# Shortening the attention/router software pipeline by one step: shared-bank schedule and per-engine instruction order

A Trainium2 kernel in raw Bass, reviewed for correctness before it was run.

## The reference

~~~python
import numpy as np
import jax
import jax.numpy as jnp
def _softmax(x, axis=-1):
    return jax.nn.softmax(x, axis=axis)
def _gelu(x):
    return jax.nn.gelu(x, approximate=True)
def _silu(x):
    return jax.nn.silu(x)
def _sigmoid(x):
    return jax.nn.sigmoid(x)
def _layernorm(x, axis=-1, eps=1e-05):
    m = jnp.mean(x, axis=axis, keepdims=True)
    v = jnp.var(x, axis=axis, keepdims=True)
    return (x - m) / jnp.sqrt(v + eps)
def _scatter_add(tgt, idx, src, axis=0):
    return tgt.at[idx].add(src)
def _segment_sum(src, seg, n):
    return jax.ops.segment_sum(src, seg, n)
kernel_name = 'mk_seq_preln_d1_jaxref_r8_246a9d'
def setup_inputs(seed: int=0):
    np.random.seed(seed)
    _w = jnp.asarray
    def _L0_attn_setup():
        import jax, jax.numpy as jnp
        import numpy as np
        import math
        N_HEAD = 16
        N_EMBD = 256
        key = jax.random.key(seed)
        k1, k2, k3, k4, k5 = jax.random.split(key, 5)
        B, T, C = (4, 256, N_EMBD)
        x = jax.random.normal(k1, (B, T, C), dtype=jnp.float32)
        s_attn = 1.0 / math.sqrt(C)
        w_attn = jax.random.normal(k2, (C, 3 * C), dtype=jnp.float32) * s_attn
        b_attn = jnp.zeros((3 * C,), dtype=jnp.float32)
        w_proj = jax.random.normal(k3, (C, C), dtype=jnp.float32) * s_attn
        b_proj = jnp.zeros((C,), dtype=jnp.float32)
        return {'x': x, 'w_attn': w_attn, 'b_attn': b_attn, 'w_proj': w_proj, 'b_proj': b_proj}
    _L0_attn_in = _L0_attn_setup()
    def _L0_ffn_setup():
        import jax, jax.numpy as jnp
        import numpy as np
        B, S, D = (1, 128, 256)
        E, K, F = (64, 8, 96)
        C = 32
        def _moe(x, router_w, w1, v1, w2):
            T = x.shape[0]
            logits = x @ router_w.T
            probs = jax.nn.softmax(logits, axis=-1)
            wts, idx = jax.lax.top_k(probs, K)
            wts = wts / jnp.sum(wts, axis=-1, keepdims=True)
            R = T * K
            e_flat = idx.reshape(-1)
            tok = jnp.arange(R) // K
            order = jnp.argsort(e_flat)
            e_s, tok_s = (e_flat[order], tok[order])
            w_s = wts.reshape(-1)[order]
            counts = jnp.bincount(e_flat, length=E)
            starts = jnp.cumsum(counts) - counts
            pos = jnp.arange(R) - starts[e_s]
            valid = pos < C
            pos_c = jnp.minimum(pos, C - 1)
            xg = jnp.zeros((E, C, D), x.dtype).at[e_s, pos_c].add(jnp.where(valid[:, None], x[tok_s], 0.0))
            h = jax.nn.silu(jnp.einsum('ecd,efd->ecf', xg, w1)) * jnp.einsum('ecd,efd->ecf', xg, v1)
            y = jnp.einsum('ecf,efd->ecd', h, w2)
            yr = y[e_s, pos_c] * jnp.where(valid, w_s, 0.0)[:, None]
            return jnp.zeros((T, D), x.dtype).at[tok_s].add(yr)
        key = jax.random.key(seed)
        k0, k1, k2, k3, k4 = jax.random.split(key, 5)
        return {'hidden_states': jax.random.normal(k0, (B, S, D), jnp.float32), 'router_w': jax.random.normal(k1, (E, D), jnp.float32) * 0.02, 'w1': jax.random.normal(k2, (E, F, D), jnp.float32) * 0.02, 'v1': jax.random.normal(k3, (E, F, D), jnp.float32) * 0.02, 'w2': jax.random.normal(k4, (E, F, D), jnp.float32) * 0.02}
    _L0_ffn_in = _L0_ffn_setup()
    _d = {'L0_attn_x': _L0_attn_in['x'], 'L0_attn_w_attn': _L0_attn_in['w_attn'], 'L0_attn_b_attn': _L0_attn_in['b_attn'], 'L0_attn_w_proj': _L0_attn_in['w_proj'], 'L0_attn_b_proj': _L0_attn_in['b_proj'], 'L0_ffn_router_w': _L0_ffn_in['router_w'], 'L0_ffn_w1': _L0_ffn_in['w1'], 'L0_ffn_v1': _L0_ffn_in['v1'], 'L0_ffn_w2': _L0_ffn_in['w2']}
    _x0 = _d['L0_attn_x']
    _d['L0_attn_x'] = jax.random.normal(jax.random.fold_in(jax.random.key(seed), 1), (4, 256, 256), dtype=_x0.dtype)
    del _x0
    return _d
def reference(L0_attn_x, L0_attn_w_attn, L0_attn_b_attn, L0_attn_w_proj, L0_attn_b_proj, L0_ffn_router_w, L0_ffn_w1, L0_ffn_v1, L0_ffn_w2):
    def _L0_attn_ref(x, w_attn, b_attn, w_proj, b_proj):
        import jax, jax.numpy as jnp
        import numpy as np
        import math
        N_HEAD = 16
        N_EMBD = 256
        B, T, C = x.shape
        H = N_HEAD
        D = C // H
        qkv = x @ w_attn + b_attn
        q, k, v = jnp.split(qkv, 3, axis=2)
        q = q.reshape(B, T, H, D).transpose(0, 2, 1, 3)
        k = k.reshape(B, T, H, D).transpose(0, 2, 1, 3)
        v = v.reshape(B, T, H, D).transpose(0, 2, 1, 3)
        scale = 1.0 / math.sqrt(D)
        att = jnp.einsum('bhqd,bhkd->bhqk', q, k) * scale
        causal = jnp.tril(jnp.ones((T, T), dtype=bool))
        att = jnp.where(causal[None, None], att, -jnp.inf)
        att = jax.nn.softmax(att.astype(jnp.float32), axis=-1).astype(att.dtype)
        y = jnp.einsum('bhqk,bhkd->bhqd', att, v)
        y = y.transpose(0, 2, 1, 3).reshape(B, T, C)
        return y @ w_proj + b_proj
    def _L0_ffn_ref(hidden_states, router_w, w1, v1, w2):
        import jax, jax.numpy as jnp
        import numpy as np
        B, S, D = (1, 128, 256)
        E, K, F = (64, 8, 96)
        C = 32
        def _moe(x, router_w, w1, v1, w2):
            T = x.shape[0]
            logits = x @ router_w.T
            probs = jax.nn.softmax(logits, axis=-1)
            wts, idx = jax.lax.top_k(probs, K)
            wts = wts / jnp.sum(wts, axis=-1, keepdims=True)
            R = T * K
            e_flat = idx.reshape(-1)
            tok = jnp.arange(R) // K
            order = jnp.argsort(e_flat)
            e_s, tok_s = (e_flat[order], tok[order])
            w_s = wts.reshape(-1)[order]
            counts = jnp.bincount(e_flat, length=E)
            starts = jnp.cumsum(counts) - counts
            pos = jnp.arange(R) - starts[e_s]
            valid = pos < C
            pos_c = jnp.minimum(pos, C - 1)
            xg = jnp.zeros((E, C, D), x.dtype).at[e_s, pos_c].add(jnp.where(valid[:, None], x[tok_s], 0.0))
            h = jax.nn.silu(jnp.einsum('ecd,efd->ecf', xg, w1)) * jnp.einsum('ecd,efd->ecf', xg, v1)
            y = jnp.einsum('ecf,efd->ecd', h, w2)
            yr = y[e_s, pos_c] * jnp.where(valid, w_s, 0.0)[:, None]
            return jnp.zeros((T, D), x.dtype).at[tok_s].add(yr)
        b, s, d = hidden_states.shape
        x = hidden_states.transpose(1, 0, 2).reshape(s * b, d)
        out = _moe(x, router_w, w1, v1, w2)
        return out.reshape(s, b, d).transpose(1, 0, 2)
    x = L0_attn_x
    x = x + _L0_attn_ref(_layernorm(x, axis=-1), L0_attn_w_attn, L0_attn_b_attn, L0_attn_w_proj, L0_attn_b_proj)
    x = x + _L0_ffn_ref(_layernorm(x, axis=-1), L0_ffn_router_w, L0_ffn_w1, L0_ffn_v1, L0_ffn_w2)
    return x
_drawn_inputs = setup_inputs
def setup_inputs(seed=0):
    import zlib
    import numpy as np
    out = dict(_drawn_inputs(seed))
    spreads = {'L0_attn_b_attn': (0.0, 0.1), 'L0_attn_b_proj': (0.0, 0.1)}
    factors = {'L0_ffn_router_w': 8.0, 'L0_ffn_w1': 8.0, 'L0_ffn_v1': 8.0, 'L0_ffn_w2': 8.0}
    for name, (base, spread) in spreads.items():
        noise = np.random.default_rng([zlib.crc32(name.encode()), seed]).standard_normal(out[name].shape)
        drawn = base * np.exp(spread * noise) if base else spread * noise
        out[name] = jnp.asarray(drawn.astype(out[name].dtype))
    for name, factor in factors.items():
        out[name] = (out[name] * factor).astype(out[name].dtype)
    return out
~~~

## The kernel before

This version passed the check below.

Parts that the change does not touch are left out, as marked.

~~~python
from contextlib import ExitStack
import concourse.bass as bass
from concourse import mybir
F32 = mybir.dt.float32
BF16 = mybir.dt.bfloat16
F16 = mybir.dt.float16
U32 = mybir.dt.uint32
ALU = mybir.AluOpType
ACT = mybir.ActivationFunctionType
AX = mybir.AxisListType
P = 128
B, T, C = 4, 256, 256
H, D = 16, 16
E, TOPK, F, CAP = 64, 8, 96, 32
KC = C // P
HT = T // P
NT = B * HT
HG = 8
NU = B * H // HG
PARTS = [(0, 0), (0, 1), (1, 0), (1, 1), (0, 2), (2, 0)]
KP = D * len(PARTS)
EPS = 1e-5
SCALE = D ** -0.5
MASKED = -1e30
EG = P // CAP
NG = E // EG
ROW = C + E
NTOK = B * T
W2S = 9
PIECES = 6
STP = 3
WARM_UP = 13
LAST_STEP = 2 * (B - 1) + 8
N_PACK = 1 + len(PARTS) + sum(pq > pk for pq, pk in PARTS)
ATTN_CONSTS = 6
MOE_CONSTS = 5
SPREAD = [2, 3, 0]
def misc_schedule():
    use = {}
    for s in range(LAST_STEP + 1):
        for b in range(B):
            if s == 2 * b + 7:
                use["logits", b] = len(use)
        if 1 <= s <= NU:
            use["negmax", s - 1] = len(use)
        for b in range(B):
            if s == 2 * b + 5:
                use["proj", b] = len(use)
        for b in range(B):
            if s == 2 * b + 6:
                use["xt", b] = len(use)
    return use
def build(nc, x, wqk, bqk, wv, bv, wproj, bproj, rwt, w13, w2, out):
    with ExitStack() as ctx:
        ent = ctx.enter_context
        def sb(name, shape, dt):
            return ent(nc.sbuf_tensor(name, shape, dt))
        def sem(name):
            return ent(nc.semaphore(name))
        x_sb = sb("x_sb", [P, NT, C], F32)
        rows = sb("rows", [P, NT, ROW], F32)
        id32 = sb("id32", [P, P], F32)
        id16 = sb("id16", [P, P], BF16)
        causal = sb("causal", [P, P], BF16)
        before = sb("before", [P, 7, P], BF16)
        ones = sb("ones", [P, 4 * P], BF16)
        spread = sb("spread", [E, NG, P], BF16)
        tokid = sb("tokid", [P, NTOK], F16)
        w_proj = sb("w_proj", [P, KC, C], F32)
        w_rt = sb("w_rt", [P, KC, E], F32)
        b_v = sb("b_v", [P, C], F32)
        b_proj = sb("b_proj", [P, C], F32)
        b_qk = sb("b_qk", [P, 4], F32)
        stats = sb("stats", [P, B, HT, 6], F32)
        mv = sb("mv", [P, B, HT, 2], F32)
# ... lines 76 to 85 left out
        m8 = sb("m8", [P, NT, 8], F32)
        negm = sb("negm", [P, HT], F32)
        wsum = sb("wsum", [P, HT], F32)
        wrec = sb("wrec", [P, HT], F32)
        lg = sb("lg", [P, HT, E], F32)
        lr = sb("lr", [P, HT, E], F32)
        ee = sb("ee", [P, HT, E], F32)
        nm = sb("nm", [P, 2, HT, HG], F32)
        nmp = sb("nmp", [P, 2, HT, 2, HG], BF16)
# ... lines 95 to 126 left out
        pt_at = at[0]
        pt = place("pt", [P, 2 * STP, 1024], F32)
        xn = nc.alloc_sbuf_tensor_at("xn", [P, B, HT, C], F32, offset=pt_at)
        a_at = at[0]
# ... lines 131 to 161 left out
        xrow = nc.dram_tensor("xrow", [NTOK, ROW], F32, kind="Internal").ap()
        ps = [ent(nc.psum_tensor(f"pair{n}", [P, 1024], F32)) for n in range(4)]
# ... lines 164 to 172 left out
        qk_ps, v_ps = sem("qk_ps"), sem("v_ps")
        h_ready, r_ready, m_ready, l_ready, v_ready = (sem("h_ready"), sem("r_ready"), sem("m_ready"),
                                                       sem("l_ready"), sem("v_ready"))
        packed = [sem(f"packed{b}") for b in range(B)]
        xb_ready = sem("xb_ready")
        s_ps, max_done = sem("s_ps"), sem("max_done")
# ... lines 179 to 183 left out
        var2_ready, rstd2_ready, xn2_ready = sem("var2_ready"), sem("rstd2_ready"), sem("xn2_ready")
        negm_ready, e_ready, sel_ready, rows_ready = (sem("negm_ready"), sem("e_ready"), sem("sel_ready"),
                                                      sem("rows_ready"))
        rows_out = [sem(f"rows_out{b}") for b in range(B)]
# ... lines 188 to 200 left out
        MISC = misc_schedule()
        misc = bank(7)
        N_SMALL = 4 * 16
# ... lines 204 to 207 left out
        def _(sp):
# ... lines 209 to 225 left out
            sp.wait_ge(ones_ready, 1)
            for b in range(B):
                sp.dma_start(pack[b][KP:KP + 2, :, 1, :, :].rearrange("r h g t -> r h (g t)"),
                             ones[0:2 * HG, :]).then_inc(packed[b], 16)
            for b in range(B):
                pair = spl[:, b % 2, :, :]
                for n, (pq, pk) in enumerate(PARTS):
                    if n == 0:
                        sp.wait_ge(h_ready, 4 * (b + 1))
                    if n == 1:
                        sp.wait_ge(m_ready, b + 1)
                    if n == 4:
                        sp.wait_ge(l_ready, b + 1)
                    dst = pack[b][n * D:(n + 1) * D, :, :, :, :]
                    iq, ik = 2 * pq, 2 * pk + 1
                    if ik > iq:
                        sp.dma_start(dst.rearrange("d h a g t -> d h (a g t)"),
                                     pair[:, iq:ik + 1:ik - iq, :]).then_inc(packed[b], 16)
                    else:
                        sp.dma_start(dst[:, :, 0, :, :].rearrange("d h g t -> d h (g t)"),
                                     pair[:, iq, :]).then_inc(packed[b], 16)
                        sp.dma_start(dst[:, :, 1, :, :].rearrange("d h g t -> d h (g t)"),
                                     pair[:, ik, :]).then_inc(packed[b], 16)
                if b < 3:
                    load_w13(b)
            for b in range(B):
                sp.wait_ge(packed[b], 16 * N_PACK)
            sp.wait_ge(l_ready, B)
            sp.wait_ge(v_ready, 4 * B)
            late = list(range(3, 8))
            for s in range(1, LAST_STEP + 2):
                if s <= NU:
                    u = s - 1
                    sp.wait_ge(misc_free, MISC["negmax", u] + 1)
                    sp.dma_start(pack[u // 2][KP:KP + 2, :, 0, u % 2, :], nmt[:, u % 2, :])\
                      .then_inc(negrow_in[u % 2], 16)
                if late:
                    load_w13(late.pop(0))
                    if not late:
                        load_w2(0)
                for b in range(B):
                    if s == 2 * b + 4:
                        sp.wait_ge(st_ps, STP * (2 * b + 2))
                        load_w13(8 + 2 * b)
                        load_w13(9 + 2 * b)
                        load_w2(1 + b)
                    if s == 2 * b + 9:
                        sp.wait_ge(rows_ready, b + 1)
                        sp.dma_start(xrow.rearrange("(h s b) c -> b s h c", b=B, h=HT)[b],
                                     rows[:, b::B, :]).then_inc(rows_out[b], 16)
                if s == LAST_STEP:
                    sp.wait_ge(pv_ps, NU)
                    for n in range(5, W2S):
                        load_w2(n)
            for g in range(W2S, NG):
                sp.wait_ge(down_ps, g - W2S + 1)
                load_w2(g)
            for n in range(B):
                sp.wait_ge(fin_ready, n + 1)
                for t in range(2 * n, 2 * n + 2):
                    b, half = t % B, t // B
                    sp.dma_start(out[b, half * P:(half + 1) * P, :], x_sb[:, t, :]).then_inc(out_done, 16)
            sp.wait_ge(out_done, 16 * NT)
        @block.gpsimd
        def _(pool):
            steps = [0]
            def link(ins):
                steps[0] += 1
                ins.then_inc(pool_step, 1)
                pool.wait_ge(pool_step, steps[0])
            link(pool.memset(id32[:, :], 0.0))
            pool.affine_select(out=id32[:, :], in_=id32[:, :], compare_op=ALU.not_equal, fill=1.0, base=0,
# ... lines 298 to 307 left out
            for b in range(B):
                pool.wait_ge(m_ready, b + 1)
                if b >= 2:
                    pool.wait_ge(packed[b - 2], 16 * N_PACK)
                pool.tensor_tensor(out=spl[:, b % 2, 4:6, :].rearrange("p a n -> p (a n)"),
                                   in0=res[:, b % 2, :, :].rearrange("p m t -> p (m t)"),
                                   in1=spl[:, b % 2, 2:4, :].rearrange("p a n -> p (a n)"),
                                   op=ALU.subtract).then_inc(l_ready, 1)
                if b == 0:
                    pow_rstd(B - 1, var_ready, rstd_ready)
# ... lines 318 to 338 left out
            pool.affine_select(out=before[:, 3:7, :], in_=before[:, 3:7, :], compare_op=ALU.is_ge, fill=0.0, base=0,
                               pattern=[[0, 4], [1, P]], channel_multiplier=-1).then_inc(moe_const, 1)
            def causal_zero(n):
                pool.wait_ge(exp_done, n + 1)
                buf, j = n % (2 * STP), n % STP
                v = pt[:, buf, :].rearrange("p (h t) -> p h t", t=T if j < 2 else P)[:, :, 0:P]
                pool.affine_select(out=v, in_=v, compare_op=ALU.is_ge, fill=0.0, base=0,
                                   pattern=[[0, 4 if j < 2 else 8], [1, P]], channel_multiplier=-1)\
                    .then_inc(causal_done, 1)
            def moe_consts(part):
                if part == 0:
                    link(pool.memset(spread[:, :, :], 0.0))
                    pool.affine_select(out=spread[:, :, :].rearrange("e g (q c) -> e g q c", q=EG),
                                       in_=spread[:, :, :].rearrange("e g (q c) -> e g q c", q=EG),
                                       compare_op=ALU.not_equal, fill=1.0, base=0,
                                       pattern=[[-EG, NG], [-1, EG], [0, CAP]], channel_multiplier=1)\
                        .then_inc(moe_const, 1)
                elif part == 1:
                    pool.iota(tokid[:, :].rearrange("p (h b s) -> p h b s", h=HT, b=B),
                              pattern=[[P * B, HT], [1, B], [B, P]], base=0, channel_multiplier=0,
                              allow_small_or_imprecise_dtypes=True).then_inc(moe_const, 1)
                elif part == 2:
                    link(pool.memset(eq4[:, :], 1.0))
                    link(pool.affine_select(out=eq4[:, :], in_=eq4[:, :], compare_op=ALU.is_ge, fill=0.0, base=0,
                                            pattern=[[-CAP, EG]], channel_multiplier=1))
                    link(pool.affine_select(out=eq4[:, :], in_=eq4[:, :], compare_op=ALU.is_ge, fill=0.0,
                                            base=CAP - 1, pattern=[[CAP, EG]], channel_multiplier=-1))
                    link(pool.iota(pc[:, :], pattern=[[-CAP, EG]], base=0, channel_multiplier=1,
                                   allow_small_or_imprecise_dtypes=True))
                    pool.tensor_tensor(out=pc[:, :], in0=pc[:, :], in1=eq4[:, :], op=ALU.mult)\
                        .then_inc(moe_const, 1)
            for s in range(LAST_STEP + 1):
                if 2 <= s < NU + 2:
                    for j in range(STP):
                        causal_zero(STP * (s - 2) + j)
                if s < 3:
                    moe_consts(s)
                for b in range(B):
                    if s == 2 * b + 5:
                        pow_rstd(b, var2_ready, rstd2_ready)
            def gather(g):
                if g % 4 == 0:
                    pool.wait_ge(tok_ready, g // 4 + 1)
                if g == 0:
                    for b in range(B):
                        pool.wait_ge(rows_out[b], 16)
                if g >= 4:
                    pool.wait_ge(xg_ps, g - 3)
                    pool.wait_ge(gate_ready, g - 3)
                pool.indirect_dma_start(out=grow[:, g % 4, :], out_offset=None, in_=xrow,
                                        in_offset=bass.IndirectOffsetOnAxis(ap=tok_i[:, g:g + 1], axis=0))\
                    .then_inc(row_in[g % 4], 16)
            for g in range(NG):
                gather(g)
        @block.scalar
        def _(act):
            def copy_xt(b):
                act.wait_ge(xt_ps, b + 1)
                if b >= 2:
                    act.wait_ge(v_ps, b - 1)
                act.activation(xnt[:, b % 2, :, :].rearrange("p k t -> p (k t)"), bank(b % 2),
                               ACT.Copy).then_inc(xt_ready, 1)
            copy_xt(0)
            act.wait_ge(scaled, 2)
            for b in range(B):
                act.wait_ge(qk_ps, b + 1)
                if b >= 2:
                    act.wait_ge(packed[b - 2], 16 * N_PACK)
                for m in range(4):
                    act.activation(spl[:, b % 2, m // 2, (m % 2) * T:(m % 2 + 1) * T],
                                   ps[1 + b % 2][:, m * T:(m + 1) * T], ACT.Identity,
                                   bias=b_qk[:, m:m + 1]).then_inc(h_ready, 1)
                if b + 1 < B:
                    copy_xt(b + 1)
                act.wait_ge(r_ready, 4 * (b + 1))
                act.activation(spl[:, b % 2, 2:4, :].rearrange("p a n -> p (a n)"),
                               res[:, b % 2, :, :].rearrange("p m t -> p (m t)"), ACT.Copy).then_inc(m_ready, 1)
            def exp_piece(n):
                act.wait_ge(st_ps, n + 1)
                if n >= 2 * STP:
                    act.wait_ge(pv_ps, n // STP - 1)
                act.activation(pt[:, n % (2 * STP), :], ps[1 + n % 2][:, :], ACT.Exp).then_inc(exp_done, 1)
            for s in range(LAST_STEP + 1):
                for b in range(B):
                    if s == 2 * b + 8:
                        act.wait_ge(negm_ready, b + 1)
                        for t in range(HT):
                            act.activation(ee[:, t, :], lg[:, t, :], ACT.Exp,
                                           bias=negm[:, t:t + 1]).then_inc(e_ready, 1)
                for b in range(B):
                    if s == 2 * b + 7:
                        act.wait_ge(misc_ps, MISC["logits", b] + 1)
                        if b:
                            act.wait_ge(sel_ready, b)
                            act.wait_ge(e_ready, HT * b)
                        act.activation(lg[:, :, :].rearrange("p t e -> p (t e)"), misc[:, 0:HT * E],
                                       ACT.Copy).then_inc(misc_free, 1)
                if 2 <= s < NU + 2:
                    exp_piece(STP * (s - 2))
                if 1 <= s <= NU:
                    u = s - 1
                    act.wait_ge(misc_ps, MISC["negmax", u] + 1)
                    if u >= 2:
                        act.wait_ge(negrow_in[u % 2], 16 * (u // 2))
                    act.activation(nmt[:, u % 2, :], misc[0:2 * HG, 0:P].bitcast(BF16), ACT.Copy)\
                        .then_inc(misc_free, 1)
                if 2 <= s < NU + 2:
                    exp_piece(STP * (s - 2) + 1)
                    exp_piece(STP * (s - 2) + 2)
                for b in range(B):
                    if s == 2 * b + 6:
                        act.wait_ge(misc_ps, MISC["xt", b] + 1)
                        act.activation(xt2[:, :, :].rearrange("p k t -> p (k t)"), misc[:, :],
                                       ACT.Copy).then_inc(misc_free, 1)
            act.wait_ge(slotc_ready, 1)
            for g in range(1, NG, 2):
                act.wait_ge(spread_ps, g + 1)
                if g > 1:
                    act.wait_ge(count_act, g // 2)
                act.activation(junk[:, 1, :], ps[SPREAD[g % 3]][:, :], ACT.Sign, bias=slot_c[:, 1:2], scale=-1.0,
                               accum_out=tok_n[:, g:g + 1]).then_inc(count_act, 1)
            for g in range(NG):
                act.wait_ge(up_ps, g + 1)
                if g:
                    act.wait_ge(hh_ready, g)
                act.activation(sil[:, :], bank(5)[:, 0:F], ACT.Silu).then_inc(sil_ready, 1)
                act.wait_ge(ht_ps, g + 1)
                if g >= 2:
                    act.wait_ge(down_ps, g - 1)
                act.activation(ht[:, g % 2, :], bank(6)[0:F, 0:P], ACT.Copy).then_inc(ht_ready, 1)
                act.wait_ge(down_ps, g + 1)
                act.wait_ge(gate_ready, g + 1)
                if g >= 2:
                    act.wait_ge(comb_ps, g - 1)
                act.activation(y3[:, g % 2, 0, :], bank(7)[:, 0:C], ACT.Copy,
                               scale=gate[:, g:g + 1]).then_inc(yh_ready, 1)
        @block.tensor
        def _(pe):
# ... lines 477 to 498 left out
            def v(b):
                if b == 0:
                    pe.wait_ge(wv_in, 16)
                if b >= 2:
                    pe.wait_ge(v_ready, 4 * (b - 1))
                for t in range(HT):
                    for k in range(KC):
# ... lines 506 to 508 left out
            pe.wait_ge(ones_ready, 1)
            for n in range(WARM_UP):
                pe.matmul(bank(7), ones[:, 0:P], ones[:, :], start=True, stop=True)
            transpose_x(0)
            for b in range(B):
# ... lines 514 to 516 left out
                v(b)
            def scores(u, p):
                b, g, n = u // 2, u % 2, PIECES * u + p
                if n == 0:
                    pe.wait_ge(attn_const, ATTN_CONSTS)
                    pe.wait_ge(xt_ready, B)
                if p == 0 and g == 0:
                    pe.wait_ge(packed[b], 16 * N_PACK)
                if n >= 2:
                    pe.wait_ge(max_done, n - 1)
# ... lines 527 to 529 left out
                pe.matmul(o[:, :, w - P:w], id16[:, :], causal[:, :].unsqueeze(1).to_broadcast([P, nh, P]),
                          start=True, stop=False, skip_group_check=True)
                for h in range(nh):
                    mm = pe.matmul(o[:, h, :], q_of(b, g, h0 + h, qt * P, (qt + 1) * P, KP),
                                   k_of(b, g, h0 + h, 0, w, KP), start=False, stop=(h == nh - 1),
                                   skip_group_check=True)
                mm.then_inc(s_ps, 1)
            def negmax(u):
# ... lines 538 to 544 left out
            def misc_wait(kind, n):
                if MISC[kind, n]:
                    pe.wait_ge(misc_free, MISC[kind, n])
                else:
                    pe.wait_ge(v_ready, 4 * B)
            def scores_t(u, j):
                b, g, n = u // 2, u % 2, STP * u + j
                if j == 0:
                    pe.wait_ge(negrow_in[u % 2], 16 * (u // 2 + 1))
# ... lines 554 to 559 left out
                if j < 2:
                    for h in range(4):
                        mm = pe.matmul(o[:, h * T:(h + 1) * T], k_of(b, g, 4 * j + h, 0, P, KP + 2),
                                       q_of(b, g, 4 * j + h, 0, T, KP + 2), start=True, stop=True)
                else:
                    for h in range(HG):
                        mm = pe.matmul(o[:, h * P:(h + 1) * P], k_of(b, g, h, P, T, KP + 2),
                                       q_of(b, g, h, P, T, KP + 2), start=True, stop=True)
                mm.then_inc(st_ps, 1)
            def pv(u, sums):
                b, g = u // 2, u % 2
                if not sums:
                    pe.wait_ge(causal_done, STP * (u + 1))
                    if u == 0:
                        pe.wait_ge(v_ready, 4 * B)
                    else:
                        pe.wait_ge(yt_ready, u)
                c0 = T if sums else 0
                for par in range(2):
                    for kt in range(HT):
                        for q in range(4):
                            h = 2 * q + par
                            w = oz[:, par, :] if sums else vz[:, kt * B + b, HG * g + h, :]
                            buf = STP * u + (h // 4 if kt == 0 else 2)
                            n = T if kt == 0 else P
                            hh0 = (h % 4 if kt == 0 else h) * n
                            mm = pe.matmul(bank(6)[32 * q:32 * q + 32, c0 + kt * P:c0 + T], w,
                                           pt[:, buf % (2 * STP), hh0:hh0 + n],
                                           start=(par == 0 and kt == 0 and not sums), stop=(par == 1 and kt == 1),
                                           skip_group_check=True)
                if sums:
                    mm.then_inc(pv_ps, 1)
            def project(b):
                pe.wait_ge(yt_ready, 2 * b + 2)
                misc_wait("proj", b)
                for t in range(HT):
                    for k in range(KC):
                        mm = pe.matmul(misc[:, t * C:(t + 1) * C], y_t[:, b % 2, k, t * P:(t + 1) * P],
                                       w_proj[:, k, :], start=(k == 0), stop=(k == KC - 1))
                mm.then_inc(misc_ps, 1)
            def transpose_xn2(b):
                pe.wait_ge(xn2_ready, HT * (b + 1))
                misc_wait("xt", b)
                for t in range(HT):
                    for k in range(KC):
                        mm = pe.transpose(misc[:, k * T + t * P:k * T + (t + 1) * P],
                                          rows[:, t * B + b, k * P:(k + 1) * P], id32[:, :])
                mm.then_inc(misc_ps, 1)
            def logits(b):
                misc_wait("logits", b)
                for t in range(HT):
                    for k in range(KC):
                        mm = pe.matmul(misc[:, t * E:(t + 1) * E], xt2[:, k, t * P:(t + 1) * P], w_rt[:, k, :],
                                       start=(k == 0), stop=(k == KC - 1))
                mm.then_inc(misc_ps, 1)
            for s in range(LAST_STEP + 1):
                live = s < NU
                if live:
                    scores(s, 0)
                    scores(s, 1)
                for b in range(B):
                    if s == 2 * b + 7:
                        logits(b)
                if 2 <= s < NU + 2:
                    scores_t(s - 2, 0)
                if 1 <= s <= NU:
                    negmax(s - 1)
                if live:
                    scores(s, 2)
                if 3 <= s < NU + 3:
                    pv(s - 3, False)
                if live:
                    scores(s, 3)
                for b in range(B):
                    if s == 2 * b + 5:
                        project(b)
                if 2 <= s < NU + 2:
                    scores_t(s - 2, 1)
                if live:
                    scores(s, 4)
                if 3 <= s < NU + 3:
                    pv(s - 3, True)
                if live:
                    scores(s, 5)
                for b in range(B):
                    if s == 2 * b + 6:
                        transpose_xn2(b)
                if 2 <= s < NU + 2:
                    scores_t(s - 2, 2)
            pe.wait_ge(sel_ready, B)
            pe.wait_ge(moe_const, MOE_CONSTS)
            pe.wait_ge(exp_done, STP * NU)
            for half in range(HT):
                srcs = [(t, ones[:, :]) for t in range(B * half)]
                srcs += [(half * B + b, before[:, 3 - b:7 - b, :].rearrange("p a t -> p (a t)")) for b in range(B)]
                for n, (t, r) in enumerate(srcs):
                    mm = pe.matmul(bank(2 + half)[0:E, :], sel[:, t, :], r, start=(n == 0), stop=(n == len(srcs) - 1))
                mm.then_inc(cum_ps, 1)
            pe.wait_ge(cumc_ready, HT)
            pe.wait_ge(misc_free, len(MISC))
            for g in range(NG):
                if g >= 3:
                    if (g - 3) % 2 == 0:
                        pe.wait_ge(count_dve, (g - 3) // 2 + 1)
                    else:
                        pe.wait_ge(count_act, (g - 3) // 2 + 1)
                for half in range(HT):
                    mm = pe.matmul(ps[SPREAD[g % 3]][:, half * 512:(half + 1) * 512], spread[:, g, :],
                                   cumc[:, half * 512:(half + 1) * 512], start=True, stop=True)
                mm.then_inc(spread_ps, 1)
            pe.wait_ge(count_dve, NG // 2)
            pe.wait_ge(count_act, NG // 2)
            def transpose_rows(g):
                pe.wait_ge(row_in[g % 4], 16 * (g // 4 + 1))
                if g:
# ... lines 675 to 678 left out
            def combine(g, n):
# ... lines 680 to 686 left out
                for t in range(NT):
                    mm = pe.matmul(bank(t // 2)[:, (t % 2) * C:(t % 2 + 1) * C], onehot[:, g % 2, t * P:(t + 1) * P],
                                   y3[:, g % 2, n, :], start=(g == 0 and n == 0 and t % 2 == 0),
                                   stop=(g == NG - 1 and n == 2), skip_group_check=True)
                    if n == 2 and (t == NT - 1 or (g == NG - 1 and t % 2)):
                        mm.then_inc(comb_ps, 1)
            transpose_rows(0)
            for g in range(NG + 1):
# ... lines 695 to 716 left out
                if g < NG:
# ... lines 718 to 721 left out
                    for q in range(EG):
                        mm = pe.matmul(bank(7)[q * CAP:(q + 1) * CAP, 0:C], ht[:, g % 2, q * CAP:(q + 1) * CAP],
                                       w2_sb[g % W2S][:, q, :], start=True, stop=True)
                    mm.then_inc(down_ps, 1)
                if g:
                    combine(g - 1, 2)
        @block.vector
        def _(dve):
# ... lines 730 to 763 left out
            for b in range(B):
                if b >= 2:
                    dve.wait_ge(l_ready, b - 1)
                for m in range(4):
                    dve.wait_ge(h_ready, 4 * b + 2 * (m // 2) + 2)
# ... lines 769 to 776 left out
                for t in range(HT):
                    for par in range(2):
                        pv_in = bank(6 + b % 2)[:, t * C:(t + 1) * C].rearrange("p (h a d) -> p h a d", a=2, d=D)
                        bias = b_v[:, :].rearrange("p (h a d) -> p h a d", a=2, d=D)
                        dve.tensor_tensor(vz[:, t * B + b, par::2, par * D:(par + 1) * D], pv_in[:, :, par, :],
                                          bias[:, :, par, :], ALU.add).then_inc(v_ready, 1)
                if b == 0:
                    moments1(3)
                    norm1(3)
            def row_max(u, p):
                n = PIECES * u + p
                dve.wait_ge(s_ps, n + 1)
                w, qt = (P, 0) if p < 2 else (T, 1)
                h0, nh = (4 * p, 4) if p < 2 else (2 * (p - 2), 2)
                dve.tensor_reduce(nm[:, u % 2, qt, h0:h0 + nh], bank(p % 2).rearrange("q (h k) -> q h k", k=w),
                                  AX.X, ALU.max, negate=True).then_inc(max_done, 1)
            def negmax_parts(u):
                dve.wait_ge(max_done, PIECES * (u + 1))
                if u >= 2:
                    dve.wait_ge(misc_ps, MISC["negmax", u - 2] + 1)
                link(dve.tensor_copy(nmp[:, u % 2, :, 0, :], nm[:, u % 2, :, :]))
                dve.tensor_tensor(nmp[:, u % 2, :, 1, :], nm[:, u % 2, :, :], nmp[:, u % 2, :, 0, :],
                                  ALU.subtract).then_inc(nmp_ready, 1)
            def normalise(u):
                b, g = u // 2, u % 2
                dve.wait_ge(pv_ps, u + 1)
                if b >= 2 and g == 0:
                    dve.wait_ge(misc_ps, MISC["proj", b - 2] + 1)
                link(dve.reciprocal(rden[:, :], bank(6)[:, T:2 * T]))
                dve.tensor_tensor(y_t[:, b % 2, g, :], bank(6)[:, 0:T], rden[:, :], ALU.mult).then_inc(yt_ready, 1)
            def residual_norm2(b):
                dve.wait_ge(misc_ps, MISC["proj", b] + 1)
                dve.wait_ge(xb_ready, HT * (b + 1))
                dve.tensor_tensor(x_sb[:, b::B, :], misc.rearrange("p (t c) -> p t c", t=HT), x_sb[:, b::B, :],
                                  ALU.add).then_inc(misc_free, 1)
                dve.wait_ge(misc_free, MISC["proj", b] + 1)
                moments(b).then_inc(var2_ready, 1)
                dve.wait_ge(rstd2_ready, b + 1)
                for t in range(HT):
                    dve.tensor_scalar(rows[:, t * B + b, 0:C], x_sb[:, t * B + b, :], mv[:, b, t, 0:1],
                                      rstd[:, b, t:t + 1], ALU.subtract, ALU.mult).then_inc(xn2_ready, 1)
            def choose(b):
                dve.wait_ge(misc_free, MISC["logits", b] + 1)
                for t in range(HT):
                    link(dve.max(m8[:, t, :], lg[:, t, :]))
                    link(dve.match_replace(lr[:, t, :], m8[:, t, :], lg[:, t, :], -3.0e38))
                if b:
                    dve.wait_ge(e_ready, HT * b)
                dve.tensor_scalar(negm[:, :], m8[:, 0:HT, 0], -1.0, None, ALU.mult).then_inc(negm_ready, 1)
                dve.tensor_tensor(sel[:, b::B, :], lr[:, :, :], lg[:, :, :], ALU.not_equal).then_inc(sel_ready, 1)
            def expert_weights(b):
                dve.wait_ge(e_ready, HT * (b + 1))
                dve.wait_ge(sel_ready, b + 1)
                link(dve.tensor_tensor(lr[:, :, :], ee[:, :, :], sel[:, b::B, :], ALU.mult))
                link(dve.tensor_reduce(wsum[:, :], lr[:, :, :], AX.X, ALU.add))
                link(dve.reciprocal(wrec[:, :], wsum[:, :]))
                for t in range(HT):
                    ins = dve.tensor_scalar(rows[:, t * B + b, C:ROW], lr[:, t, :], wrec[:, t:t + 1], None, ALU.mult)
                    if t == HT - 1:
                        ins.then_inc(rows_ready, 1)
                    else:
                        link(ins)
            for s in range(LAST_STEP + 1):
                if s < NU:
                    for p in range(PIECES):
                        row_max(s, p)
                    negmax_parts(s)
                if 3 <= s < NU + 3:
                    normalise(s - 3)
                for b in range(B):
                    if s == 2 * b + 8:
                        expert_weights(b)
                for b in range(B):
                    if s == 2 * b + 5:
                        residual_norm2(b)
                    if s == 2 * b + 7:
                        choose(b)
            dve.wait_ge(moe_const, MOE_CONSTS)
            link(dve.tensor_reduce(slot_c[:, 0:1], pc[:, :], AX.X, ALU.add))
            dve.tensor_scalar(slot_c[:, 1:2], slot_c[:, 0:1], 0.5, None, ALU.add).then_inc(slotc_ready, 1)
            dve.wait_ge(pv_ps, NU)
            for half in range(HT):
                dve.wait_ge(cum_ps, half + 1)
                dve.tensor_scalar(cumc[:, half * 512:(half + 1) * 512], bank(2 + half)[0:E, :], 2.0 * CAP, None,
                                  ALU.min).then_inc(cumc_ready, 1)
            for g in range(0, NG, 2):
                dve.wait_ge(spread_ps, g + 1)
                if g:
                    dve.wait_ge(count_dve, g // 2)
                dve.tensor_scalar(junk[:, 0, :], ps[SPREAD[g % 3]][:, :], slot_c[:, 0:1], 0.0, ALU.is_le, ALU.add,
                                  accum_out=tok_n[:, g:g + 1]).then_inc(count_dve, 1)
                if g % 4 == 2:
                    dve.wait_ge(count_act, g // 2 + 1)
                    dve.wait_ge(count_dve, g // 2 + 1)
                    odd = tok_n[:, g - 1:g + 2:2]
                    link(dve.tensor_scalar(odd, odd, 0.5, NTOK / 2, ALU.mult, ALU.add))
                    dve.tensor_scalar(tok_i[:, g - 2:g + 2], tok_n[:, g - 2:g + 2], NTOK - 1.0, None, ALU.min)\
                        .then_inc(tok_ready, 1)
            def take_rows(g):
                dve.wait_ge(row_in[g % 4], 16 * (g // 4 + 1))
                link(dve.tensor_tensor(g4[:, :], grow[:, g % 4, C + EG * g:C + EG * (g + 1)], eq4[:, :], ALU.mult))
                dve.tensor_reduce(gate[:, g:g + 1], g4[:, :], AX.X, ALU.add).then_inc(gate_ready, 1)
# ... lines 879 to 909 left out
_INS = ["x", "wqk", "bqk", "wv", "bv", "wproj", "bproj", "rwt", "w13", "w2"]
def kernel(L0_attn_x, L0_attn_w_attn, L0_attn_b_attn, L0_attn_w_proj, L0_attn_b_proj, L0_ffn_router_w, L0_ffn_w1,
# ... lines 912 to 929 left out
    args = [nc.dram_tensor(f"in_{n}", host[n].shape, mybir.dt.from_np(host[n].dtype), kind="ExternalInput").ap()
            for n in _INS]
    out = nc.dram_tensor("out_0", (B, T, C), F32, kind="ExternalOutput").ap()
# ... lines 933 to 936 left out
~~~

## The change

The change pulls the post-attention work of each batch element forward. Projection, residual, second layernorm and transpose all run in step 2b+5, router logits, expert choice and exponentials in step 2b+6, and expert weights in step 2b+7, so the main loop needs one step fewer. `misc_schedule` and the loops of all five engines are reordered to match, with DVE's row maxima spread around the residual, norm and normalise work and the Pool's rstd placed after the first causal mask. SP issues the first negative-max row before it waits for all packing, and two warm-up matmuls are dropped.

~~~diff
--- before.py
+++ after.py
@@ -28,27 +28,26 @@
 NTOK = B * T
 W2S = 9
 PIECES = 6
 STP = 3
-WARM_UP = 13
-LAST_STEP = 2 * (B - 1) + 8
+WARM_UP = 11
+LAST_STEP = 2 * (B - 1) + 7
 N_PACK = 1 + len(PARTS) + sum(pq > pk for pq, pk in PARTS)
 ATTN_CONSTS = 6
 MOE_CONSTS = 5
 SPREAD = [2, 3, 0]
 def misc_schedule():
     use = {}
     for s in range(LAST_STEP + 1):
         for b in range(B):
-            if s == 2 * b + 7:
+            if s == 2 * b + 6:
                 use["logits", b] = len(use)
+            if s == 2 * b + 5:
+                use["proj", b] = len(use)
         if 1 <= s <= NU:
             use["negmax", s - 1] = len(use)
         for b in range(B):
             if s == 2 * b + 5:
-                use["proj", b] = len(use)
-        for b in range(B):
-            if s == 2 * b + 6:
                 use["xt", b] = len(use)
     return use
 def build(nc, x, wqk, bqk, wv, bv, wproj, bproj, rwt, w13, w2, out):
     with ExitStack() as ctx:
@@ -247,19 +246,20 @@
                         sp.dma_start(dst[:, :, 1, :, :].rearrange("d h g t -> d h (g t)"),
                                      pair[:, ik, :]).then_inc(packed[b], 16)
                 if b < 3:
                     load_w13(b)
-            for b in range(B):
-                sp.wait_ge(packed[b], 16 * N_PACK)
-            sp.wait_ge(l_ready, B)
-            sp.wait_ge(v_ready, 4 * B)
             late = list(range(3, 8))
             for s in range(1, LAST_STEP + 2):
                 if s <= NU:
                     u = s - 1
                     sp.wait_ge(misc_free, MISC["negmax", u] + 1)
                     sp.dma_start(pack[u // 2][KP:KP + 2, :, 0, u % 2, :], nmt[:, u % 2, :])\
                       .then_inc(negrow_in[u % 2], 16)
+                if s == 1:
+                    for b in range(B):
+                        sp.wait_ge(packed[b], 16 * N_PACK)
+                    sp.wait_ge(l_ready, B)
+                    sp.wait_ge(v_ready, 4 * B)
                 if late:
                     load_w13(late.pop(0))
                     if not late:
                         load_w2(0)
@@ -268,9 +268,9 @@
                         sp.wait_ge(st_ps, STP * (2 * b + 2))
                         load_w13(8 + 2 * b)
                         load_w13(9 + 2 * b)
                         load_w2(1 + b)
-                    if s == 2 * b + 9:
+                    if s == 2 * b + 8:
                         sp.wait_ge(rows_ready, b + 1)
                         sp.dma_start(xrow.rearrange("(h s b) c -> b s h c", b=B, h=HT)[b],
                                      rows[:, b::B, :]).then_inc(rows_out[b], 16)
                 if s == LAST_STEP:
@@ -368,15 +368,17 @@
                     pool.tensor_tensor(out=pc[:, :], in0=pc[:, :], in1=eq4[:, :], op=ALU.mult)\
                         .then_inc(moe_const, 1)
             for s in range(LAST_STEP + 1):
                 if 2 <= s < NU + 2:
-                    for j in range(STP):
-                        causal_zero(STP * (s - 2) + j)
-                if s < 3:
-                    moe_consts(s)
+                    causal_zero(STP * (s - 2))
                 for b in range(B):
                     if s == 2 * b + 5:
                         pow_rstd(b, var2_ready, rstd2_ready)
+                if 2 <= s < NU + 2:
+                    causal_zero(STP * (s - 2) + 1)
+                    causal_zero(STP * (s - 2) + 2)
+                if s < 3:
+                    moe_consts(s)
             def gather(g):
                 if g % 4 == 0:
                     pool.wait_ge(tok_ready, g // 4 + 1)
                 if g == 0:
@@ -419,15 +421,9 @@
                     act.wait_ge(pv_ps, n // STP - 1)
                 act.activation(pt[:, n % (2 * STP), :], ps[1 + n % 2][:, :], ACT.Exp).then_inc(exp_done, 1)
             for s in range(LAST_STEP + 1):
                 for b in range(B):
-                    if s == 2 * b + 8:
-                        act.wait_ge(negm_ready, b + 1)
-                        for t in range(HT):
-                            act.activation(ee[:, t, :], lg[:, t, :], ACT.Exp,
-                                           bias=negm[:, t:t + 1]).then_inc(e_ready, 1)
-                for b in range(B):
-                    if s == 2 * b + 7:
+                    if s == 2 * b + 6:
                         act.wait_ge(misc_ps, MISC["logits", b] + 1)
                         if b:
                             act.wait_ge(sel_ready, b)
                             act.wait_ge(e_ready, HT * b)
@@ -441,13 +437,19 @@
                     if u >= 2:
                         act.wait_ge(negrow_in[u % 2], 16 * (u // 2))
                     act.activation(nmt[:, u % 2, :], misc[0:2 * HG, 0:P].bitcast(BF16), ACT.Copy)\
                         .then_inc(misc_free, 1)
+                for b in range(B):
+                    if s == 2 * b + 6:
+                        act.wait_ge(negm_ready, b + 1)
+                        for t in range(HT):
+                            act.activation(ee[:, t, :], lg[:, t, :], ACT.Exp,
+                                           bias=negm[:, t:t + 1]).then_inc(e_ready, 1)
                 if 2 <= s < NU + 2:
                     exp_piece(STP * (s - 2) + 1)
                     exp_piece(STP * (s - 2) + 2)
                 for b in range(B):
-                    if s == 2 * b + 6:
+                    if s == 2 * b + 5:
                         act.wait_ge(misc_ps, MISC["xt", b] + 1)
                         act.activation(xt2[:, :, :].rearrange("p k t -> p (k t)"), misc[:, :],
                                        ACT.Copy).then_inc(misc_free, 1)
             act.wait_ge(slotc_ready, 1)
@@ -617,36 +619,36 @@
                 if live:
                     scores(s, 0)
                     scores(s, 1)
                 for b in range(B):
-                    if s == 2 * b + 7:
+                    if s == 2 * b + 6:
                         logits(b)
                 if 2 <= s < NU + 2:
                     scores_t(s - 2, 0)
+                for b in range(B):
+                    if s == 2 * b + 5:
+                        project(b)
                 if 1 <= s <= NU:
                     negmax(s - 1)
                 if live:
                     scores(s, 2)
                 if 3 <= s < NU + 3:
                     pv(s - 3, False)
                 if live:
                     scores(s, 3)
-                for b in range(B):
-                    if s == 2 * b + 5:
-                        project(b)
+                if 3 <= s < NU + 3:
+                    pv(s - 3, True)
+                if live:
+                    scores(s, 4)
                 if 2 <= s < NU + 2:
                     scores_t(s - 2, 1)
                 if live:
-                    scores(s, 4)
-                if 3 <= s < NU + 3:
-                    pv(s - 3, True)
-                if live:
                     scores(s, 5)
-                for b in range(B):
-                    if s == 2 * b + 6:
-                        transpose_xn2(b)
                 if 2 <= s < NU + 2:
                     scores_t(s - 2, 2)
+                for b in range(B):
+                    if s == 2 * b + 5:
+                        transpose_xn2(b)
             pe.wait_ge(sel_ready, B)
             pe.wait_ge(moe_const, MOE_CONSTS)
             pe.wait_ge(exp_done, STP * NU)
             for half in range(HT):
@@ -803,15 +805,16 @@
                 if b >= 2 and g == 0:
                     dve.wait_ge(misc_ps, MISC["proj", b - 2] + 1)
                 link(dve.reciprocal(rden[:, :], bank(6)[:, T:2 * T]))
                 dve.tensor_tensor(y_t[:, b % 2, g, :], bank(6)[:, 0:T], rden[:, :], ALU.mult).then_inc(yt_ready, 1)
-            def residual_norm2(b):
+            def residual(b):
                 dve.wait_ge(misc_ps, MISC["proj", b] + 1)
                 dve.wait_ge(xb_ready, HT * (b + 1))
                 dve.tensor_tensor(x_sb[:, b::B, :], misc.rearrange("p (t c) -> p t c", t=HT), x_sb[:, b::B, :],
                                   ALU.add).then_inc(misc_free, 1)
                 dve.wait_ge(misc_free, MISC["proj", b] + 1)
                 moments(b).then_inc(var2_ready, 1)
+            def norm2(b):
                 dve.wait_ge(rstd2_ready, b + 1)
                 for t in range(HT):
                     dve.tensor_scalar(rows[:, t * B + b, 0:C], x_sb[:, t * B + b, :], mv[:, b, t, 0:1],
                                       rstd[:, b, t:t + 1], ALU.subtract, ALU.mult).then_inc(xn2_ready, 1)
@@ -836,22 +839,32 @@
                         ins.then_inc(rows_ready, 1)
                     else:
                         link(ins)
             for s in range(LAST_STEP + 1):
-                if s < NU:
-                    for p in range(PIECES):
-                        row_max(s, p)
-                    negmax_parts(s)
+                live = s < NU
+                if live:
+                    row_max(s, 0)
+                    row_max(s, 1)
+                for b in range(B):
+                    if s == 2 * b + 5:
+                        residual(b)
+                if live:
+                    row_max(s, 2)
+                for b in range(B):
+                    if s == 2 * b + 5:
+                        norm2(b)
+                    if s == 2 * b + 6:
+                        choose(b)
+                    if s == 2 * b + 7:
+                        expert_weights(b)
+                if live:
+                    row_max(s, 3)
                 if 3 <= s < NU + 3:
                     normalise(s - 3)
-                for b in range(B):
-                    if s == 2 * b + 8:
-                        expert_weights(b)
-                for b in range(B):
-                    if s == 2 * b + 5:
-                        residual_norm2(b)
-                    if s == 2 * b + 7:
-                        choose(b)
+                if live:
+                    row_max(s, 4)
+                    row_max(s, 5)
+                    negmax_parts(s)
             dve.wait_ge(moe_const, MOE_CONSTS)
             link(dve.tensor_reduce(slot_c[:, 0:1], pc[:, :], AX.X, ALU.add))
             dve.tensor_scalar(slot_c[:, 1:2], slot_c[:, 0:1], 0.5, None, ALU.add).then_inc(slotc_ready, 1)
             dve.wait_ge(pv_ps, NU)
~~~

## The check

The check is the build for the chip, then a run in the instruction-level simulator with its race detector on. The run must end, and the outputs must be finite and agree with the reference within bounds. The ways it can end:

A. it passes
B. a data race: two accesses to the same memory (SBUF, PSUM or DRAM) that nothing orders, a PSUM bank conflict among them
C. a semaphore race: a wait that different increments can meet, or an increment or clear that is not ordered with a wait and can change what the wait sees
D. deadlock or hang: instructions wait on each other for ever, whether the build finds the cycle, the simulator stops, or the run times out
E. NaN or inf turns up in an output or on the way
F. wrong values: finite, but they differ from the reference by more than the check allows
G. a read of memory that was never written or still holds another tile's data, or an access out of bounds
H. the build refuses the kernel: no space, an operand or instruction that the hardware rules do not allow, or a check of the builder such as low-precision accumulation
I. the chip stops the program with an error

## The review, before the run

**Shared bank 7 (`misc`).** This is the riskiest area, because `MISC` numbers must equal PE issue order.
- The new schedule gives negmax0–3 = 0–3, proj0 = 4, negmax4 = 5, xt0 = 6, logits0 = 7, negmax5 = 8, proj1 = 9, negmax6 = 10, xt1 = 11, logits1 = 12, negmax7 = 13, proj2 = 14, xt2 = 15, logits2 = 16, proj3 = 17, xt3 = 18, logits3 = 19.
- PE issues `logits`, `project`, `negmax`, then `transpose_xn2` in a step, which is the same order.
- Each use waits for `misc_free` of the previous use, and each free waits for its own `misc_ps`. The increments from ACT and DVE are therefore totally ordered, and no wait can be met by the wrong one.

**Deadlock, odd step s = 2b+5.** This place deserves the least trust.
- `project(b)` needs `yt_ready` 2b+2, from `normalise(2b+1)` in DVE step 2b+4.
- DVE reaches `residual(b)` after row maxima 0 and 1, whose scores PE issues before `project`.
- PE `negmax(s-1)` needs the residual's free and `nmp_ready` from the end of DVE step s-1.
- `norm2` needs the Pool's `pow_rstd`, which sits behind `causal_zero(3(s-2))`. That needs only `scores_t(s-2,0)` and its exp, both before `project` can block anything.
- `scores(s,4)` needs `row_max(s,2)`, and `scores(s,5)` needs `row_max(s,3)` after `norm2`. Neither feeds the rstd chain, so there is no cycle.
- `transpose_xn2` comes last in the PE step, after `norm2`.

**Deadlock, even step s = 2b+6.**
- ACT copies logits, runs the first exp, copies negmax, and only then waits `negm_ready`.
- `choose(b)` sits after `row_max(s,2)`. It needs the logits copy and PE's `scores(s,2)`, both obtainable by then.
- `scores_t(s-2,1)` needs nothing from the `ee` exponentials.

**Buffers reused.**
- `xt2`: logits(b) waits for the xt copy through `misc_free`. The next copy waits for `misc_ps` of xt(b+1), which follows logits(b) on PE.
- `lg`: the copy waits `sel_ready` b and `e_ready` 2b.
- `negm`: `choose` waits `e_ready` HT*b.
- `ee`: the write of b waits `negm_ready` b+1, which DVE raises after `expert_weights(b-1)`.
- `lr`: the order stays choose(b), weights(b), choose(b+1). At step 7 the loop gives weights(0) then norm2(1), which touch different columns of `rows`.
- `rows`: the store at SP step 2b+8 waits `rows_ready` b+1. `norm2(b)` is ordered before it through xn2, xt, logits and choose.
- `y_t`: still guarded by the `misc_ps` of proj b-2.
- Bank 6: `pv` still waits `yt_ready` u, and nothing else writes that bank between the two `pv` halves.
- `pt`: `exp_piece` waits `pv_ps` s-3, raised in PE step s-1.

**SP.**
- Moving the `packed`, `l_ready` and `v_ready` waits behind the first negative-max DMA is safe. That DMA waits `misc_free` 1, which follows PE's full wait on `packed[0]`, so the ones row is ordered too.
- The late w13 loads still follow all the moved waits.
- Step 14 is inside `range(1, LAST_STEP + 2)`, so the b = 3 rows are stored.
- The w2 loads 5–8 at step 13 still follow `rows_ready` 3 and `pv_ps` 8. `rows_ready` 3 still implies `residual(3)`, since DVE runs it before `expert_weights(2)` in step 11.

**Loop ends.** The largest steps used are 11 (proj, xt), 12 (logits, choose, exp) and 13 (weights), and all are ≤ `LAST_STEP` = 13. The last `pv` and `normalise` are at step 10. The final waits `misc_free` 20, `sel_ready` 4 and `exp_done` 24 are met.

**Numerics.** The arithmetic, shapes and access patterns of every instruction are unchanged. The dropped warm-up matmuls write data nobody reads.

**Residual doubt.** An ordering in code not shown, such as overlaid weight slots or the waits for `w_proj` and `w_rt`, could have leaned on the old positions. Every moved consumer still comes well after the prologue.

Chances: A 0.90, B 0.04, C 0.01, D 0.03, E 0.003, F 0.007, G 0.005, H 0.003, I 0.002.

Forecast: A

## The result

The version passed the check.

## An earlier try

An earlier version of this change deadlocked:

~~~text
DeadlockException: Deadlock detected!
simulate(): machine quiescent with 46 timeline(s) still parked — deadlock:
  core 0 I-1266: parked on DeviceAcquire { device: Engine { engine: PE, component: WAIT_STAGE }, role: OTHER, parts: DeviceParts { mask: 65535, mode: 0 } }
  core 0 I-1266: parked on SemWait { wait: SyncWait { sync_type: semaphore, id: 133, ant_name: Some("max_done"), wait_mode: sem_ge_imm, wait_value: Some(34), wait_reg: None }, receive_overhead_ns: 29 }
  core 0 I-1267: parked on DeviceAcquire { device: Engine { engine: PE, component: WAIT_STAGE }, role: OTHER, parts: DeviceParts { mask: 65535, mode: 0 } }
  core 0 I-1268: parked on DeviceAcquire { device: Engine { engine: PE, component: WAIT_STAGE }, role: OTHER, parts: DeviceParts { mask: 65535, mode: 0 } }
  core 0 I-1270: parked on DeviceAcquire { device: Engine { engine: PE, component: WAIT_STAGE }, role: OTHER, parts: DeviceParts { mask: 65535, mode: 0 } }
  core 0 I-1271: parked on DeviceAcquire { device: Engine { engine: PE, component: WAIT_STAGE }, role: OTHER, parts: DeviceParts { mask: 65535, mode: 0 } }
[cut]
~~~

From that version to this one:

~~~diff
--- before.py
+++ after.py
@@ -363,25 +363,27 @@
                                             pattern=[[-CAP, EG]], channel_multiplier=1))
                     link(pool.affine_select(out=eq4[:, :], in_=eq4[:, :], compare_op=ALU.is_ge, fill=0.0,
                                             base=CAP - 1, pattern=[[CAP, EG]], channel_multiplier=-1))
                     link(pool.iota(pc[:, :], pattern=[[-CAP, EG]], base=0, channel_multiplier=1,
                                    allow_small_or_imprecise_dtypes=True))
                     pool.tensor_tensor(out=pc[:, :], in0=pc[:, :], in1=eq4[:, :], op=ALU.mult)\
                         .then_inc(moe_const, 1)
             for s in range(LAST_STEP + 1):
                 if 2 <= s < NU + 2:
-                    for j in range(STP):
-                        causal_zero(STP * (s - 2) + j)
-                if s < 3:
-                    moe_consts(s)
+                    causal_zero(STP * (s - 2))
                 for b in range(B):
                     if s == 2 * b + 5:
                         pow_rstd(b, var2_ready, rstd2_ready)
+                if 2 <= s < NU + 2:
+                    causal_zero(STP * (s - 2) + 1)
+                    causal_zero(STP * (s - 2) + 2)
+                if s < 3:
+                    moe_consts(s)
             def gather(g):
                 if g % 4 == 0:
                     pool.wait_ge(tok_ready, g // 4 + 1)
                 if g == 0:
                     for b in range(B):
                         pool.wait_ge(rows_out[b], 16)
                 if g >= 4:
                     pool.wait_ge(xg_ps, g - 3)
                     pool.wait_ge(gate_ready, g - 3)
~~~

## Which parts matter

Each of these was run through the same check:

- the change without its part at lines 251 to 272 (from `for b in range(B):`) of the kernel before: deadlocked ("DeadlockException: Deadlock detected! / simulate(): machine quiescent with 22 timeline(s) still parked — deadlock: /   core 0 I-1722: parked on DeviceAcquire { device: Engine { engine: PE, component: WAIT_STAGE }, role: OTHER, parts: DeviceParts { mask: 65535, mode: 0 } }")
- the change without its part at lines 372 to 429 (from `for j in range(STP):`) of the kernel before: deadlocked ("DeadlockException: Deadlock detected! / simulate(): machine quiescent with 46 timeline(s) still parked — deadlock: /   core 0 I-1275: parked on DeviceAcquire { device: Engine { engine: PE, component: WAIT_STAGE }, role: OTHER, parts: DeviceParts { mask: 65535, mode: 0 } }")
- the change without its part at lines 445 to 621 (from `if 2 <= s < NU + 2:`) of the kernel before: deadlocked ("DeadlockException: Deadlock detected! / simulate(): machine quiescent with 40 timeline(s) still parked — deadlock: /   core 0 I-1293: parked on DeviceAcquire { device: Engine { engine: PE, component: WAIT_STAGE }, role: OTHER, parts: DeviceParts { mask: 65535, mode: 0 } }")

## Why

**Odd steps, s = 2b+5: the Pool order decides.** In the earlier try, Pool ran all three `causal_zero` calls of a step before `pow_rstd(b, var2_ready, rstd2_ready)`. Take s = 5, in code order:
- DVE: `row_max(5,0)`, `row_max(5,1)`, `residual(0)`, `row_max(5,2)`, `norm2(0)`, then `row_max(5,3)`.
- PE: `scores(5,4)`, `scores_t(3,1)`, `scores(5,5)`, then `scores_t(3,2)`.
- Pool in the earlier try: `causal_zero(9)`, `(10)`, `(11)`, then `pow_rstd(0)`.

`scores(5,5)` has n = 6·5+5 = 35 and waits `max_done` 34. Before `norm2(0)`, DVE has raised 5·6+3 = 33. `norm2(0)` waits `rstd2_ready` 1, which is behind Pool's `causal_zero(11)`. That call waits `exp_done` 12, so `st_ps` 12, raised by `scores_t(3,2)`, which stands after `scores(5,5)` on PE. The cycle closes. The report names this wait: `ant_name: Some("max_done")`, `wait_value: Some(34)`.

In the version that passed, only `causal_zero(STP * (s - 2))` of that step's masks stands before `pow_rstd`. It needs `scores_t(s-2, 0)`, which PE issues before `project(b)`. The reverse direction also holds. Pool now waits `var2_ready` before the other two masks. However, `project(b)` needs `normalise(2b+1)` and `pv(2b+1)`, whose masks Pool finished in step 2b+3.

The run without lines 372 to 429 also keeps the old Pool order and deadlocked, also with 46 timelines parked. That run also puts ACT's logits copy back to step 2b+7, behind the new `negm_ready` wait of step 2b+6. It therefore holds a second cycle and isolates nothing. The earlier try does.

**SP and the shorter loop.** `range(1, LAST_STEP + 2)` now ends at 14. The run without lines 251 to 272 keeps `if s == 2 * b + 9:`, which for b = 3 asks for step 15. The store of batch 3 is never issued, `rows_out[3]` stays 0, and Pool waits on it in `gather(0)`. With `2 * b + 8` the store falls in step 14. The same run also restores the packing waits ahead of the loop. By the code that placement only delays the first row, but moving it alone was not run.

**Bank 7.** `misc_free` and `misc_ps` are plain counts, so `misc_schedule` must match PE's issue order and every copier must sit where its use falls. The new numbers do match:
- s = 5: proj0 4, negmax4 5, xt0 6.
- s = 6: logits0 7, negmax5 8.

The run without lines 445 to 621 leaves the xt copy at the end of ACT step 6 and PE's `logits(0)` in step 7. ACT's copy of logits0 comes earlier in that step and waits `misc_ps` 8. PE's `logits(0)` waits `misc_free` 7, and `negmax(5)`, which in that run stands before it on PE, waits 8; both need the later xt copy. That run also contains no `ee` activation at all, so `e_ready` would stay 0 and `expert_weights(0)` could never pass. Its log lines do not say which wait was reached first.

**Buffers reused.** `lg` is held by `act.wait_ge(sel_ready, b)` and `act.wait_ge(e_ready, HT * b)`. `xt2` is held by the bank 7 chain. `ee` and `lr` are held by DVE's own order of `expert_weights(b-1)` before `choose(b)` together with a wait: for `lr`, DVE's `link` wait on `dve.max`, ahead of the `match_replace` that overwrites it; for `ee`, ACT's `negm_ready` wait. The passing run raised no race on any of them. A missing wait here would be expected to show as a race rather than a deadlock; none was run.

**Not settled.** No run shows what the split of `row_max`, the two fewer warm-up matmuls or the PE reorder each contribute. No timing is shown.

## On a chip

The order rests on semaphore counts and each engine's program order, so by the code shown it should not depend on how long an instruction takes. Speed, which the reordering and `WARM_UP` aim at, is not shown by any run. A PSUM bank touched by two engines at once in the same 32-partition quadrant is a hardware error on the chip (the Trainium skill, "PSUM — Partial Sum Buffer"), and only the simulator's timing has been tried.

## The review in hindsight

The forecast was right, and the step that decided it was the odd-step trace. The review set Pool's `pow_rstd` behind `causal_zero(3(s-2))` alone. It then noted that "`scores(s,5)` needs `row_max(s,3)` after `norm2`" and concluded that neither score feeds the rstd chain. That is the edge on which the earlier try deadlocked, at `max_done` 34, and the review marked this place as deserving the least trust.

It also counted that step 14 lies inside SP's range, so batch 3 is stored. The run without the SP part, which by the code never issues that store, deadlocked. Its table of `MISC` numbers is correct.

One step was thinner than the rest. The review did not check the reverse direction, that `var2_ready` can arrive before Pool's second and third masks of the step. It holds, because `project(b)` depends on no mask later than step 2b+3.

## What to carry to other kernels

When work is moved to an earlier step of a hand-scheduled pipeline, write each engine's order for one full step and follow every new or moved wait back to its producer, including producers that stand behind unrelated work in another engine's queue. Here three masks ahead of one small Pool operation closed a cycle through four engines, and letting only the first mask precede it opened the cycle. When a loop is made shorter, put the last index into every `s ==` condition on every engine. When several engines share one buffer by counted turns, move the schedule table, the producer and the copier together.
